# A change to a kernel

A Trainium2 kernel in Tile for eight cores. Each change is traced through the code before it is run; then its result is given, and at the end why.

## The inputs

From the reference program:

~~~python
kernel_name = 'mk_adaln_ffn_d2_seqx_r4_01d0be'
~~~

The reference program's inputs, by name, type and shape, before any split over the cores:

~~~text
x: bfloat16 [16, 256, 256]
cond_1024: bfloat16 [16, 256]
L0_cond_W: bfloat16 [256, 512]
L0_cond_b: bfloat16 [256]
L0_cond_alpha: bfloat16 [256]
L0_ffn_gate_w: bfloat16 [256, 8]
L0_ffn_gate_b: bfloat16 [8]
L0_ffn_w1: bfloat16 [8, 256, 1024]
L0_ffn_b1: bfloat16 [8, 1024]
L0_ffn_w2: bfloat16 [8, 1024, 256]
L0_ffn_b2: bfloat16 [8, 256]
L1_cond_router_w: bfloat16 [8, 256]
L1_cond_router_t_w: bfloat16 [8, 256]
L1_cond_router_bias: bfloat16 [8]
L1_cond_sw1: bfloat16 [512, 256]
L1_cond_sw3: bfloat16 [512, 256]
L1_cond_sw2: bfloat16 [256, 512]
L1_cond_rw1: bfloat16 [8, 128, 256]
L1_cond_rw2: bfloat16 [8, 256, 128]
L1_ffn_w1: bfloat16 [1024, 256]
L1_ffn_b1: bfloat16 [1024]
L1_ffn_w2: bfloat16 [256, 1024]
L1_ffn_b2: bfloat16 [256]
~~~

## The kernel

This version passes the check below. Parts that the changes do not touch are left out, as marked.

~~~python
import concourse.bass as bass
import concourse.tile as tile
from concourse import mybir
from concourse.masks import make_identity
from concourse.libnrt import PhysicalAddress, get_dma_mask_from_physical, logical_to_physical_core_id
BF = mybir.dt.bfloat16
F16 = mybir.dt.float16
F32 = mybir.dt.float32
U32 = mybir.dt.uint32
A = mybir.AluOpType
AF = mybir.ActivationFunctionType
AX = mybir.AxisListType
ET = mybir.EngineType
GROUP = [list(range(8))]
MAGIC = 12582912.0
D = 256
T = 256
NEWTON = 5
def input_shard_spec():
    s = ("core_a", "core_b", "hbm")
    return {"x": (s, None, None), "cond_1024": (s, None)}
def kernel(tc, ins, outs):
    nc = tc.nc
    with tc.sbuf_pool(name="const", bufs=1) as cp:
        K(tc, ins, outs[0], cp).run()
class K:
    def __init__(self, tc, ins, out, cp):
        self.tc, self.nc, self.ins, self.out = tc, tc.nc, ins, out
        self.cp = cp
        nc = tc.nc
        self.V, self.S, self.G, self.PE = nc.vector, nc.scalar, nc.gpsimd, nc.tensor
    def bank(self, shape, dt=F32, name="pt"):
        return self.ps.tile(shape, dt, name=name, tag="b", bufs=self.nb)
    def c(self, shape, dt, name):
        return self.cp.tile(shape, dt, name=name)
    def t(self, shape, dt, name):
        return self.tp.tile(shape, dt, name=name)
    def tc_tile(self, shape, dt, name):
        return self.tp.tile(shape, dt, name=name, bufs=1)
    def run(self):
        with self.tc.sbuf_pool(name="mw", bufs=1) as self.mw:
            self.load()
            self.nb = 2
            with self.tc.psum_pool(name="psh", bufs=1, reuse_waits="tile") as self.ps:
                self.head()
            with self.tc.psum_pool(name="psr", bufs=1, reuse_waits="tile") as self.prt:
                self.route_tiles()
                with self.tc.psum_pool(name="ps0", bufs=1, reuse_waits="tile") as self.ps, self.tc.sbuf_pool(name="rnnp", bufs=1) as self.tp:
                    self.rnn()
                self.nb = 6
                with self.tc.sbuf_pool(name="fall", bufs=1, reuse_waits="tile") as self.tp, self.tc.psum_pool(name="psf", bufs=1, reuse_waits="tile") as self.ps:
                    self.route0()
            with self.tc.sbuf_pool(name="moep", bufs=2, reuse_waits="tile") as self.tp, self.tc.psum_pool(name="ps1", bufs=1, reuse_waits="tile") as self.ps:
                with self.tc.manual_schedule(engines={ET.PE, ET.Activation, ET.DVE, ET.Pool, ET.SP}):
                    self.moe()
        with self.tc.sbuf_pool(name="late", bufs=1, reuse_waits="tile") as self.cp, self.tc.sbuf_pool(name="latet", bufs=3, reuse_waits="tile") as self.tp:
            self.land = self.c([128, 4, 8, D], BF, "land")
            self.pid = self.nc.partition_id()
            self.nb = 4
            with self.tc.psum_pool(name="ps2", bufs=1, reuse_waits="tile") as self.ps:
                with self.tc.manual_schedule(engines={ET.PE, ET.Activation, ET.DVE}):
                    self.cond1()
                    self.quant_x()
                    self.ffn1()
                self.store()
    def load(self):
        nc, ins, c = self.nc, self.ins, self.c
        sy, ac = nc.sync, nc.scalar
        mw = lambda shape, name: self.mw.tile(shape, BF, name=name)
        self.vec0 = c([128, 8], BF, "vec0")
        self.vec = c([90, 128], BF, "vec")
        flat = lambda nm: (ins[nm][:, :].flatten() if len(ins[nm].shape) == 2 else ins[nm][:]).rearrange("(n p) -> n p", p=128)
        col = lambda nm: (ins[nm][:, :].flatten() if len(ins[nm].shape) == 2 else ins[nm][:]).rearrange("(n p) -> p n", p=128)
        with nc.allow_non_contiguous_dma("a few hundred elements, one per partition"):
            sy.dma_start(self.vec0[:, 0:2], col("L0_cond_b"))
            self.brow = c([1, D], BF, "brow")
            ac.dma_start(self.brow[:], ins["L0_cond_b"][None, :])
            ac.dma_start(self.vec0[:, 2:4], col("L0_cond_alpha"))
            ac.dma_start(self.vec0[:, 4:8], col("cond_1024"))
        self.xT = c([128, 2, 512], BF, "xT")
        self.WT = c([128, 4, D], BF, "WT")
        xf = ins["x"][:, :, :].flatten_outer_dims()
        sy.dma_start_transpose(self.WT[:, 2:4], ins["L0_cond_W"][:, D:2 * D])
        sy.dma_start_transpose(self.xT[:, :, 0:T], xf[0:T, :])
        sy.dma_start_transpose(self.xT[:, :, T:2 * T], xf[T:2 * T, :])
        sy.dma_start_transpose(self.WT[:, 0:2], ins["L0_cond_W"][:, 0:D])
        self.ident = c([128, 128], BF, "ident")
        make_identity(nc, self.ident[:])
        r0 = 0
        for nm, n in [("L1_ffn_b1", 8), ("L1_ffn_b2", 2), ("L0_ffn_b1", 64), ("L0_ffn_b2", 16)]:
            nc.gpsimd.dma_start(self.vec[r0:r0 + n, :], flat(nm))
            r0 += n
        self.gw = c([128, 2, 8], BF, "gw")
        sy.dma_start(self.gw[:], ins["L0_ffn_gate_w"][:, :].rearrange("(k p) e -> p k e", p=128))
        self.gb_bc = c([128, 8], BF, "gb_bc")
        sy.dma_start(self.gb_bc[:], ins["L0_ffn_gate_b"][None, :].to_broadcast([128, 8]))
        self.w1s = mw([128, 8, 2, 1024], "w1s")
        self.w2s = mw([128, 8, 8, D], "w2s")
        self.f1 = mw([128, 8, D], "f1")
        self.f2 = mw([128, 2, 1024], "f2")
        for e in range(8):
            if e == 2:
                sy.dma_start(self.f1[:], ins["L1_ffn_w1"][:, :].rearrange("(o p) i -> p o i", p=128))
                sy.dma_start(self.f2[:], ins["L1_ffn_w2"][:, :].rearrange("(o p) i -> p o i", p=128))
            sy.dma_start(self.w1s[:, e], ins["L0_ffn_w1"][e].rearrange("(k p) f -> p k f", p=128))
            sy.dma_start(self.w2s[:, e], ins["L0_ffn_w2"][e].rearrange("(k p) f -> p k f", p=128))
        self.s13T = c([128, 2, 8, 128], BF, "s13T")
        self.s2T = c([128, 4, 2, 128], BF, "s2T")
        self.r1T = c([128, 2, 8, 128], BF, "r1T")
        self.r2T = c([128, 8, 2, 128], BF, "r2T")
        self.f1T = c([128, 8, 2, 128], BF, "f1T")
        self.f2T = c([128, 2, 8, 128], F16, "f2T")
        self.rb_bc = c([128, 8], BF, "rb_bc")
        sy.dma_start(self.rb_bc[:], ins["L1_cond_router_bias"][None, :].to_broadcast([128, 8]))
        self.fb2_bc = c([128, D], BF, "fb2_bc")
        sy.dma_start(self.fb2_bc[:], ins["L1_ffn_b2"][None, :].to_broadcast([128, D]))
        self.rw_tok = c([8, 2, D], BF, "rw_tok")
# ... lines 118 to 125 left out
    def head(self):
        c, V, S, G, PE, ident = self.c, self.V, self.S, self.G, self.PE, self.ident
        self.vecT = c([128, 98], F32, "vecT")
        act0 = c([128, 1], F32, "act0")
# ... lines 130 to 134 left out
        V.memset(self.ones1[:], 1.0)
        pw = self.bank([128, 512], F32, "pw")
        for i in range(9):
            PE.matmul(pw[:], wz[:, 0:128], wz[:], start=True, stop=True)
        self.ident16 = c([128, 128], F16, "ident16")
        V.tensor_copy(self.ident16[:], ident[:])
        self.nid16 = c([128, 128], F16, "nid16")
        V.tensor_scalar(self.nid16[:], ident[:], -1.0, None, op0=A.mult)
        V.tensor_copy(self.vecT[:, 0:8], self.vec0[:])
        vecT = self.vecT
# ... lines 145 to 161 left out
        for s in range(2):
            V.tensor_scalar(self.xc[:, :, s * T:(s + 1) * T], self.xT[:, :, s * T:(s + 1) * T], 6e4, -6e4, op0=A.min, op1=A.max)
        self.dal = c([128, 2, 128], F16, "dal")
        self.dle = c([128, 2, 128], F16, "dle")
        for k in range(2):
            G.tensor_scalar(self.dle[:, k, :], ident[:], self.leak[:, k:k + 1], 0.0, op0=A.mult, op1=A.add)
        for k in range(2):
            G.tensor_scalar(self.dal[:, k, :], ident[:], self.nalpha[:, k:k + 1], 0.0, op0=A.mult, op1=A.add)
        self.Wh16 = c([128, 2, D], F16, "Wh16")
        G.tensor_copy(self.Wh16[:], self.WT[:, 0:2, :])
    def late_consts(self):
        c, V, G, PE, ident = self.c, self.V, self.G, self.PE, self.ident
        self.gw16 = c([128, 2, 8], F16, "gw16")
        G.tensor_copy(self.gw16[:], self.gw[:])
        self.iota8 = c([128, 8], F32, "iota8")
        G.iota(self.iota8[:], pattern=[[1, 8]], base=0, channel_multiplier=0, allow_small_or_imprecise_dtypes=True)
        self.sel8 = c([8, 8, 128], BF, "sel8")
        G.tensor_copy(self.sel8[:], ident[:8, :8].unsqueeze(2).to_broadcast([8, 8, 128]))
        self.ones = c([128, 128], F32, "ones")
        G.memset(self.ones[:], 1.0)
# ... lines 182 to 185 left out
        self.sel16 = c([8, 8, 128], F16, "sel16")
        G.tensor_copy(self.sel16[:], ident[:8, :8].unsqueeze(2).to_broadcast([8, 8, 128]))
        self.iota512 = c([128, 512], F16, "iota512")
        G.iota(self.iota512[:], pattern=[[1, 512]], base=1, channel_multiplier=0, allow_small_or_imprecise_dtypes=True)
        self.iotap = c([128, 8], F32, "iotap")
        G.iota(self.iotap[:], pattern=[[128, 8]], base=1, channel_multiplier=1, allow_small_or_imprecise_dtypes=True)
        self.ones_r = c([1, 128], F32, "ones_r")
        G.memset(self.ones_r[:], 1.0)
        self.identf = c([128, 128], F32, "identf")
        G.tensor_copy(self.identf[:], ident[:])
    def gates(self, s, pg, P):
        PE = self.PE
        for k in range(2):
            ks = slice(k * 128, (k + 1) * 128)
            for j in range(2):
                PE.matmul(pg[:, k, :], self.WT[:, 2 + j, ks], self.xT[:, j, s * T:(s + 1) * T], start=j == 0, stop=P is None and j == 1)
            if P is not None:
                for j in range(2):
                    PE.matmul(pg[:, k, :], self.Wh16[:, j, ks], P[:, j, 1:1 + T], start=False, stop=j == 1)
    def rnn(self):
        V, S, G, PE, t = self.V, self.S, self.G, self.PE, self.t
# ... lines 207 to 209 left out
        LAST = 4
        un = []
        K2 = range(2)
        one = lambda nm: self.ps.tile([128, T], F32, name=nm, tag=nm, bufs=1)
        prs = [one(f"pr{k}") for k in K2]
        pres = [one(f"pe{k}") for k in K2]
        for s in range(2):
# ... lines 217 to 221 left out
            z["pg"] = [one(f"pg{k}") if s else self.prt.tile([128, 512], F32, name=f"pg0{k}", tag=("psr", "ptk")[k], bufs=1) for k in K2]
# ... lines 223 to 225 left out
            un.append(z)
        def xpart(s):
            z = un[s]
            for k in K2:
                PE.matmul(z["pg"][k][:, 0:T], self.brow[:, k * 128:(k + 1) * 128], self.ones1[:], start=True, stop=False, skip_group_check=True)
        def zpart(s, it=0):
            z = un[s]
            for k in K2:
                ks = slice(k * 128, (k + 1) * 128)
                for j in K2:
                    PE.matmul(z["pg"][k][:, 0:T], self.WT[:, 2 + j, ks], self.xT[:, j, s * T:(s + 1) * T], start=it == LAST and j == 0, stop=j == 1, skip_group_check=True)
        def hpart(s, it, js):
            z = un[s]
            src = z["H"] if it in (1, LAST) else z["d"]
            if it:
                for j in js:
                    for k in K2:
                        PE.matmul(z["pg"][k][:, 0:T], self.Wh16[:, j, k * 128:(k + 1) * 128], src[:, j, 1:1 + T], start=False, stop=j == 1, skip_group_check=True)
        def sig(s, it, k):
            z = un[s]
            S.activation(z["g"][:, k, :], z["pg"][k][:, 0:T], AF.Sigmoid, bias=self.b0[:, k:k + 1] if it == LAST else 0.0)
        def mulu(s, it, k):
            z = un[s]
            V.tensor_tensor(z["u"][:, k, :], z["g"][:, k, :], z["x"][:, k, :], A.mult)
            if it == 0:
                V.tensor_tensor(z["u"][:, k, 0:1], z["u"][:, k, 0:1], self.lc[:, s, k:k + 1], A.add)
        def pre(s, it, k):
            z = un[s]
            if not it:
                return
            P = z["H"][:, k, 1:1 + T]
            if it < 3:
                PE.matmul(z["pe"][k][:], self.dle[:, k, :], P, start=True, stop=False)
            else:
                PE.matmul(z["pe"][k][:], id16[:], P, start=True, stop=False)
                PE.matmul(z["pe"][k][:], self.dal[:, k, :], P, start=False, stop=False)
            PE.matmul(z["pe"][k][:], id16[:], z["u"][:, k, :], start=False, stop=True)
        def tanh(s, it, k):
            z = un[s]
            dst = z["HT"] if it == LAST else z["f"]
            S.activation(dst[:, k, :], z["pe"][k][:] if it else z["u"][:, k, :], AF.Tanh)
        def sq(s, it, k):
            z = un[s]
            if it < 3 and k:
                S.activation(z["q"][:, k, :], z["f"][:, k, :], AF.Square)
            elif it < 3:
                V.tensor_tensor(z["q"][:, k, :], z["f"][:, k, :], z["f"][:, k, :], A.mult)
        def mm(s, it):
            z = un[s]
            if it == 3:
                G.tensor_tensor(z["m"][:], z["J"][:], z["H"][:, :, 1:1 + T], A.mult)
        def rpart(s, it, k):
            z = un[s]
            if not it:
                return
            PE.matmul(z["pr"][k][:], nid16[:], z["m"][:, k, :] if it == 3 else z["H"][:, k, 2:2 + T], start=True, stop=False)
            PE.matmul(z["pr"][k][:], id16[:], (z["HT"] if it == LAST else z["f"])[:, k, :], start=False, stop=True)
        def jac(s, it, k):
            z = un[s]
            if it < 3:
                a, b = (self.kleak[:, 2 + k:3 + k], self.kleak[:, k:k + 1]) if it == 0 else (self.nleak[:, k:k + 1], self.leak[:, k:k + 1])
                (G if k and it else V).tensor_scalar(z["J"][:, k, :], z["q"][:, k, :], a, b, op0=A.mult, op1=A.add)
        def scan(s, it, k):
            z = un[s]
            if it == 0:
                V.tensor_tensor_scan(z["H"][:, k, 2:2 + T], z["J"][:, k, :], z["f"][:, k, :], 0.0, op0=A.mult, op1=A.add)
            elif it < 3:
                V.tensor_tensor_scan(z["d"][:, k, 2:2 + T], z["J"][:, k, :], z["pr"][k][:], 0.0, op0=A.mult, op1=A.add)
            else:
                V.tensor_tensor_scan(z["H"][:, k, 2:2 + T], z["J"][:, k, :], z["pr"][k][:], self.vecT[:, 4 + 2 * s + k:5 + 2 * s + k], op0=A.mult, op1=A.add)
        def add(s, it, k):
            z = un[s]
            if it in (1, 2):
                G.tensor_tensor(z["H"][:, k, 2:2 + T], z["H"][:, k, 2:2 + T], z["d"][:, k, 2:2 + T], A.add)
# ... lines 300 to 327 left out
        with self.tc.manual_schedule(engines={ET.PE, ET.Activation, ET.DVE, ET.Pool}):
            xpart(0)
            xpart(1)
            zpart(0)
            zpart(1)
            for i in range(6):
                PE.matmul(prs[0][:], self.wz[:, 0:128], self.xT[:, 0, T:2 * T], start=True, stop=True)
            for s in K2:
                for k in K2:
# ... lines 337 to 349 left out
            self.psr = self.prt.tile([128, 512], F32, name="psr", tag="psr", bufs=1)
            f = (1, LAST)
            def tail_warm(n):
                for i in range(n):
                    PE.matmul(pres[i % 2][:], self.wz[:, 0:128], self.wz[:, 0:T], start=True, stop=True)
            hpart(*f, (1,))
            self.route_logits(0)
# ... lines 357 to 375 left out
            tail_warm(4)
            self.route_mask(1, True)
            self.route_counts()
            self.route_tok(1)
            tail_warm(8)
    def slow_rnn(self):
        V, S, G, PE, t, tc = self.V, self.S, self.G, self.PE, self.tc_tile, self.tc
        H = [t([128, 2, 258], F16, f"sH{s}") for s in range(2)]
        g, u, f, q, d = (t([128, 2, T], F16, f"s{n}") for n in "gufqd")
        J = t([128, 2, T], F16, "sJ")
# ... lines 386 to 388 left out
        def sweep(s, out):
            pg = self.bank([128, 2, T], F32, "spg")
            pre = self.bank([128, 2, T], F32, "spre")
            self.gates(s, pg, H[s])
            for k in range(2):
                S.activation(g[:, k, :], pg[:, k, :], AF.Sigmoid, bias=self.b0[:, k:k + 1])
            V.tensor_tensor(u[:], g[:], self.xc[:, :, s * T:(s + 1) * T], A.mult)
            for k in range(2):
                V.scalar_tensor_tensor(pre[:, k, :], H[s][:, k, 1:1 + T], self.leak[:, k:k + 1], u[:, k, :], op0=A.mult, op1=A.add)
            S.activation(out, pre[:], AF.Tanh)
        with tc.For_i(0, T):
            for s in range(2):
                sweep(s, f[:])
                V.tensor_tensor(q[:], f[:], f[:], A.mult)
                V.tensor_tensor(u[:], f[:], H[s][:, :, 2:2 + T], A.subtract)
                for k in range(2):
                    V.tensor_scalar(J[:, k, :], q[:, k, :], self.nleak[:, k:k + 1], self.leak[:, k:k + 1], op0=A.mult, op1=A.add)
                    V.tensor_tensor_scan(d[:, k, :], J[:, k, :], u[:, k, :], 0.0, op0=A.mult, op1=A.add)
                V.tensor_tensor(H[s][:, :, 2:2 + T], H[s][:, :, 2:2 + T], d[:], A.add)
                V.tensor_scalar(H[s][:, :, 2:2 + T], H[s][:, :, 2:2 + T], 1.0, -1.0, op0=A.min, op1=A.max)
        for s in range(2):
            sweep(s, self.HT[:, :, s * T:(s + 1) * T])
    def absmax(self, i):
        V = self.V
        if i == 0:
            c = self.c
            self.sw1 = c([128, 8], F32, "sw1")
            self.sw2 = c([128, 2], F32, "sw2")
            self.am2 = c([128, 2, 4], F32, "am2")
        if i < 4:
            V.tensor_reduce(self.sw1[:, i * 2:i * 2 + 2], self.f1[:, i * 2:i * 2 + 2], AX.X, A.max, apply_absolute_value=True)
        else:
            i -= 4
            V.tensor_reduce(self.am2[:, i // 2, (i % 2) * 2:(i % 2) * 2 + 2], self.f2[:, i // 2, (i % 2) * 512:(i % 2) * 512 + 512].rearrange("p (a b) -> p a b", a=2), AX.X, A.max, apply_absolute_value=True)
    def scales(self, w):
        V, c = self.V, self.c
        if w == 0:
            self.isw = c([128, 10], F32, "isw")
            sw, isw = self.sw1, self.isw[:, 0:8]
        else:
            V.tensor_reduce(self.sw2[:], self.am2[:], AX.X, A.max)
            sw, isw = self.sw2, self.isw[:, 8:10]
        V.tensor_scalar(sw[:], sw[:], 1e-8, 1.0 / 127.0, op0=A.max, op1=A.mult)
        V.reciprocal(isw, sw[:])
    def quantise(self, i):
        G, isw = self.G, self.isw
        if i == 0:
            self.q1 = self.mw.tile([128, 8, D], BF, name="q1")
            self.q2w = self.mw.tile([128, 2, 1024], F16, name="q2w")
        q1, q2w = self.q1, self.q2w
        qt = self.t([128, 512], F32, "qt")
        if i < 4:
            for j in range(2):
                o = i * 2 + j
                G.tensor_scalar(qt[:, j * D:(j + 1) * D], self.f1[:, o, :], isw[:, o:o + 1], MAGIC, op0=A.mult, op1=A.add)
            G.tensor_scalar(q1[:, i * 2:i * 2 + 2, :].rearrange("p a b -> p (a b)"), qt[:], -MAGIC, 1.0, op0=A.add, op1=A.mult)
        else:
            o = i - 4
            sl = (slice(None), o // 2, slice((o % 2) * 512, (o % 2) * 512 + 512))
            G.tensor_scalar(qt[:], self.f2[sl], isw[:, 8 + o // 2:9 + o // 2], MAGIC, op0=A.mult, op1=A.add)
            G.tensor_scalar(q2w[sl], qt[:], -MAGIC, 1.0, op0=A.add, op1=A.mult)
            if o == 3:
                self.nc.sync.dma_start_transpose(self.f1T[:].rearrange("p a b c -> p (a b) c"), q1[:].rearrange("p a b -> p (a b)"))
                self.nc.sync.dma_start_transpose(self.f2T[:].rearrange("p a b c -> p (a b) c"), q2w[:].rearrange("p a b -> p (a b)"))
    def prep(self):
        c, S, G, PE, ident = self.c, self.S, self.G, self.PE, self.ident
        self.rwT = c([128, 2, 2, 8], BF, "rwT")
        pr = self.bank([128, 4, 8], BF)
        for j in range(2):
            for k in range(2):
                PE.transpose(pr[:, j * 2 + k, :], self.rw_tok[:, j, k * 128:(k + 1) * 128], ident[:8, :8])
        S.copy(self.rwT[:].rearrange("p j k e -> p (j k) e"), pr[:])
        self.condbc = c([128, 4, 128], BF, "condbc")
        G.tensor_copy(self.condbc[:], self.condb[:].rearrange("p s c -> p (s c)").unsqueeze(2).to_broadcast([128, 4, 128]))
    def diagonals(self):
        G, c = self.G, self.c
        self.dg = c([128, 2, 2, 128], F32, "dgs")
        for j in range(2):
            for k in range(2):
                src = self.isw[:, 8 + k:9 + k] if j else self.sw2[:, k:k + 1]
                G.tensor_scalar(self.dg[:, j, k, :], self.identf[:], src, 0.0, op0=A.mult, op1=A.add)
        self.b1s = c([128, 8], F32, "b1s")
        G.tensor_tensor(self.b1s[:], self.vecT[:, 8:16], self.isw[:, 0:8], A.mult)
    def out_scales(self):
        c, S, G, PE = self.c, self.S, self.G, self.PE
        self.swb = c([128, 2, D], F32, "swb")
        pw = self.bank([128, 2, D])
        for j in range(2):
            for k in range(2):
                PE.matmul(pw[:, j, k * 128:(k + 1) * 128], self.ones[:], self.dg[:, j, k, :], start=True, stop=True)
        S.copy(self.swb[:], pw[:])
        self.b2r = c([128, D], F32, "b2r")
        G.tensor_tensor(self.b2r[:], self.swb[:, 1], self.fb2_bc[:], A.mult)
    def top2_tiles(self, tag):
        c = self.c
        return c([128, 4, 8], F32, tag + "mx"), c([128, 4, 8], U32, tag + "ix"), c([128, 4, 8], F32, tag + "ixf"), c([128, 2, 4, 8], F32, tag + "oh")
    def top2(self, scores, tiles):
        V = self.V
        mx, ix, ixf, oh = tiles
        for t in range(4):
            V.max(mx[:, t, :], scores[:, t, :])
        for t in range(4):
            V.max_index(ix[:, t, :], mx[:, t, :], scores[:, t, :])
        V.tensor_copy(ixf[:], ix[:])
        for j in range(2):
            V.tensor_tensor(oh[:, j], self.iota8[:].unsqueeze(1).to_broadcast([128, 4, 8]), ixf[:, :, j:j + 1].to_broadcast([128, 4, 8]), A.is_equal)
        return oh
    def route_tiles(self):
        c = self.c
        self.Htok = c([128, 4, 2, 128], BF, "Htok")
        self.lg = c([128, 4, 8], F32, "lg")
        self.mx = c([128, 4, 8], F32, "amx")
        self.ix = c([128, 4, 8], U32, "aix")
        self.oh = c([128, 2, 4, 8], F32, "aoh")
        self.m = c([128, 4, 8], BF, "m")
        self.rk1 = c([128, 4, 8], F32, "rk1")
        self.okr = c([128, 4], BF, "okr")
        self.ii = c([128, 17], mybir.dt.int32, "ii")
        self.slot_tiles = c([128, 8], F32, "off"), c([128, 4, 8], F32, "pslot"), c([128, 2, 4, 8], F32, "pj"), c([128, 8], F32, "pos")
        self.pos16 = c([128, 8], F16, "pos16")
        self.V.memset(self.slot_tiles[0][:], 0.0)
    def logit_bank(self, s):
        return self.psr[:, s * 64:s * 64 + 16].rearrange("p (t e) -> p t e", t=2)
    def route_logits(self, s):
        pl = self.logit_bank(s)
        for t in range(2):
            for k in range(2):
                self.PE.matmul(pl[:, t, :], self.HT[:, k, (2 * s + t) * 128:(2 * s + t + 1) * 128], self.gw16[:, k, :], start=k == 0, stop=k == 1)
    def route_max(self, s):
        V = self.V
        ts = slice(2 * s, 2 * s + 2)
        V.tensor_tensor(self.lg[:, ts], self.logit_bank(s), self.gb_bc[:].unsqueeze(1).to_broadcast([128, 2, 8]), A.add)
        for t in range(2 * s, 2 * s + 2):
            V.max(self.mx[:, t, :], self.lg[:, t, :])
        for t in range(2 * s, 2 * s + 2):
            V.max_index(self.ix[:, t, :], self.mx[:, t, :], self.lg[:, t, :])
    def converged(self):
        ok = self.okr
        self.V.tensor_scalar(ok[:], self.res[:], 1e-4, None, op0=A.is_le)
        for j in range(4):
            self.PE.matmul(self.psr[:, 448:449], self.onesb[:], ok[:, j:j + 1], start=j == 0, stop=j == 3)
    def route_tok(self, s):
        ts = slice(2 * s, 2 * s + 2)
        pt = self.prt.tile([128, 2, 2, 128], F16, name=f"ptk{s}", tag="ptk", bufs=1)
        for t in range(2):
            for k in range(2):
                tt = s * 2 + t
                self.PE.transpose(pt[:, t, k, :], self.HT[:, k, tt * 128:(tt + 1) * 128], self.ident16[:])
        self.S.copy(self.Htok[:, ts], pt[:])
    def route_mask(self, s, vote=False):
        V = self.V
        ts = slice(2 * s, 2 * s + 2)
        for j in range(2):
            V.tensor_tensor(self.oh[:, j, ts], self.iota8[:].unsqueeze(1).to_broadcast([128, 2, 8]), self.ix[:, ts, j:j + 1].to_broadcast([128, 2, 8]), A.is_equal)
        if vote:
            self.converged()
        V.tensor_tensor(self.m[:, ts], self.oh[:, 0, ts], self.oh[:, 1, ts], A.add)
    def route_counts(self):
        V, PE, m = self.V, self.PE, self.m
        pr = self.psr[:, 256:288].rearrange("p (t e) -> p t e", t=4)
        pc = self.psr[:, 384:392]
        PE.matmul(pr, self.upper[:], m[:], start=True, stop=False, skip_group_check=True)
        for t in range(3):
            PE.matmul(pr[:, t + 1:4, :], self.onesb[:], m[:, t, :].unsqueeze(1).to_broadcast([128, 3 - t, 8]), start=False, stop=t == 2, skip_group_check=True)
        for t in range(4):
            PE.matmul(pc, self.onesb[:], m[:, t, :], start=t == 0, stop=t == 3)
# ... lines 555 to 560 left out
    def route0(self):
        V, S, G, PE, c, nc = self.V, self.S, self.G, self.PE, self.c, self.nc
        _, v = nc.values_load_multi_w_load_instructions(self.ii[0:1, 0:17], min_val=0, max_val=1024, skip_runtime_bounds_check_because="counts of 512 tokens, in order, and of 512 votes")
        with self.tc.If(v[16] < 512):
            self.slow_rnn()
            for s in range(2):
# ... lines 567 to 573 left out
    def slots(self):
        V = self.V
        off, pslot, pj, pos = self.slot_tiles
        V.tensor_tensor(pslot[:], self.rk1[:], off[:].unsqueeze(1).to_broadcast([128, 4, 8]), A.add)
        V.tensor_tensor(pj[:], self.oh[:], pslot[:].unsqueeze(1).to_broadcast([128, 2, 4, 8]), A.mult)
        V.tensor_reduce(pos[:], pj[:].rearrange("p j t e -> p (j t) e"), AX.X, A.add)
        V.tensor_copy(self.pos16[:], pos[:])
    def positions(self):
        S, PE, c = self.S, self.PE, self.c
        pp = self.bank([8, 128], F16)
        PE.transpose(pp[:], self.pos16[:], self.ident16[:])
        self.posT = c([8, 128], F16, "posT")
        S.copy(self.posT[:], pp[:])
    def positions2(self):
        S, PE, c, posT = self.S, self.PE, self.c, self.posT
        self.posbc = c([128, 2, 512], F16, "posbc")
        for j in range(2):
            pb = self.bank([128, 512])
            for t in range(4):
                PE.matmul(pb[:, t * 128:(t + 1) * 128], self.sel16[:, j * 4 + t, :], posT[:], start=True, stop=True)
            S.copy(self.posbc[:, j, :], pb[:])
    def moe(self):
        nc, V, S, G, PE, c = self.nc, self.V, self.S, self.G, self.PE, self.c
        self.x1b = c([128, 2, 512], BF, "x1b")
        yT = [self.tc_tile([128, 1536], BF, f"yT{k}") for k in range(2)]
        py = [self.ps.tile([128, 512], F32, name=f"py{k}", tag=f"y{k}", bufs=1) for k in range(2)]
        OHT = self.OHT = c([128, 8, 512], BF, "OHT")
# ... lines 601 to 603 left out
        E = [dict() for _ in range(8)]
# ... lines 605 to 609 left out
        def width(e, nm):
            eng = {"p": PE, "a": S, "v": V}[nm]
            r = eng.shape_register(e % 4)
            eng.move_shape([r], [[(1, self.cv[e])]])
            E[e][nm] = r
        def dy(e, ap, nm):
            if nm not in E[e]:
                width(e, nm)
            return ap.shape_from_register(E[e][nm])
        def onehot(e, ts):
            if ts[0] == 0:
                E[e]["OH"] = self.t([128, 4, 512], BF, "OH")
            for t in ts:
                V.tensor_scalar(dy(e, E[e]["OH"][:, t, :], "v"), dy(e, self.iota512[:], "v"), self.rk1[:, t, e:e + 1], None, op0=A.is_equal)
        def gather(e):
            xs = E[e]["xs"] = self.t([128, 2, 512], BF, "xs")
            for k in range(2):
                px = self.bank([128, 512])
                for t in range(4):
                    PE.matmul(dy(e, px[:], "p"), self.Htok[:, t, k, :], dy(e, E[e]["OH"][:, t, :], "p"), start=t == 0, stop=t == 3)
                if k and e < 2:
                    S.activation(dy(e, xs[:, k, :], "a"), dy(e, px[:], "a"), AF.Copy)
                else:
                    V.tensor_copy(dy(e, xs[:, k, :], "v"), dy(e, px[:], "v"))
        def up(e, f):
            if f == 0:
                E[e]["h1"] = self.t([128, 8, 512], BF, "h1")
            h1, xs = E[e]["h1"], E[e]["xs"]
            ph = self.bank([128, 512])
            for k in range(2):
                PE.matmul(dy(e, ph[:], "p"), self.w1s[:, e, k, f * 128:(f + 1) * 128], dy(e, xs[:, k, :], "p"), start=k == 0, stop=k == 1)
            bcol = self.vecT[:, 18 + e * 8 + f:19 + e * 8 + f]
            if f not in ((3, 7) if e >= 2 else (4,) if e else ()):
                S.activation(dy(e, h1[:, f, :], "a"), dy(e, ph[:], "a"), AF.Relu, bias=bcol)
            else:
                V.tensor_scalar(dy(e, h1[:, f, :], "v"), dy(e, ph[:], "v"), bcol, 0.0, op0=A.add, op1=A.max)
        def down(e, k):
            for f in range(8):
                PE.matmul(dy(e, py[k][:], "p"), self.w2s[:, e, f, k * 128:(k + 1) * 128], dy(e, E[e]["h1"][:, f, :], "p"), start=f == 0, stop=f == 7)
            bcol, dst = self.vecT[:, 82 + e * 2 + k:83 + e * 2 + k], yT[k][:, bass.ds(self.ov[e], 512)]
            if e < 5:
                ye = yes[k][e % 2]
                if k:
                    V.tensor_scalar(dy(e, ye[:], "v"), dy(e, py[k][:], "v"), bcol, None, op0=A.add)
                else:
                    S.activation(dy(e, ye[:], "a"), dy(e, py[k][:], "a"), AF.Identity, bias=bcol)
                nc.sync.dma_start(dst, ye[:])
            elif k:
                V.tensor_scalar(dst, py[k][:], bcol, None, op0=A.add)
            else:
                S.activation(dst, py[k][:], AF.Identity, bias=bcol)
        def oht(b):
            V.tensor_scalar(OHT[:, b, :], self.posbc[:, 0, :], self.iotap[:, b:b + 1], None, op0=A.is_equal)
            V.tensor_scalar(o2[:, b, :], self.posbc[:, 1, :], self.iotap[:, b:b + 1], None, op0=A.is_equal)
            G.tensor_tensor(OHT[:, b, :], OHT[:, b, :], o2[:, b, :], A.add)
        for k in range(2):
            PE.matmul(py[k][:], self.wz[:, 0:128], self.wz[:], start=True, stop=True)
        onehot(0, range(4))
        gather(0)
        pv = self.bank([128, 90], BF)
        PE.transpose(pv[:], self.vec[:], self.ident[:90, :90])
        S.copy(self.vecT[:, 8:98], pv[:])
        onehot(1, range(4))
        chores = {(0, 5): ((self.slots,),), (2, 5): ((oht, 0),), (2, 7): ((oht, 1),), (3, 5): ((oht, 2),), (3, 7): ((oht, 3),),
                  (4, 5): ((oht, 4),), (4, 7): ((oht, 5),), (5, 5): ((oht, 6),), (5, 7): ((oht, 7),)}
        def chore(e, f):
            for fn, *args in chores.get((e, f), ()):
                fn(*args)
        for e in range(8):
            for f in range(8):
                up(e, f)
                if f == 1 and e < 6:
                    onehot(e + 2, range(4))
                if f == 3:
                    if e < 7:
                        gather(e + 1)
                    if e:
                        down(e - 1, 0)
                if (e, f) == (1, 4):
                    self.positions()
                if (e, f) == (2, 1):
                    self.positions2()
                if f in (1, 5):
                    chore(e, f)
            if e:
                down(e - 1, 1)
            chore(e, 7)
            if e == 5:
                self.prep()
        down(7, 0)
        down(7, 1)
        pa = [[self.bank([128, 256]) for k in range(2)] for h in range(2)]
        for h in range(2):
            for k in range(2):
                PE.matmul(pa[h][k][:], self.ident[:], self.xT[:, k, h * 256:h * 256 + 256], start=True, stop=False)
        for k in range(2):
            for h in range(2):
                pt = self.bank([128, 4, 128], BF)
                for i in range(4):
                    b = h * 4 + i
                    PE.transpose(pt[:, i, :], yT[k][:, b * 128:(b + 1) * 128], self.ident[:])
                (V.tensor_copy if h else S.copy)(ysl[:, h * 4:h * 4 + 4, k, :], pt[:])
        for h in range(2):
            hs = slice(h * 256, h * 256 + 256)
            for k in range(2):
                for b in range(8):
                    PE.matmul(pa[h][k][:], ysl[:, b, k, :], OHT[:, b, hs], start=False, stop=b == 7)
                S.copy(self.x1b[:, k, hs], pa[h][k][:])
        for w in range(2):
            for i in range(4):
                self.absmax(4 * w + i)
            self.scales(w)
            for i in range(4):
                self.quantise(4 * w + i)
        self.diagonals()
    def logits1(self, ts):
        PE, pl = self.PE, self.pl
        for t in ts:
            for k in range(2):
                PE.matmul(pl[:, t, :], self.condbc[:, (t // 2) * 2 + k, :], self.rwT[:, 1, k, :], start=k == 0, stop=False)
            for k in range(2):
                PE.matmul(pl[:, t, :], self.x1b[:, k, t * 128:(t + 1) * 128], self.rwT[:, 0, k, :], start=False, stop=k == 1)
    def route1(self):
        V, S, PE, c = self.V, self.S, self.PE, self.c
        pl = self.pl
        sg = c([128, 4, 8], F32, "sg")
        S.activation(sg[:], pl[:], AF.Tanh, scale=0.5)
        V.tensor_scalar(sg[:], sg[:], 0.5, 0.5, op0=A.mult, op1=A.add)
        sel = c([128, 4, 8], F32, "sel")
        V.tensor_tensor(sel[:], sg[:], self.rb_bc[:].unsqueeze(1).to_broadcast([128, 4, 8]), A.add)
        oh = self.top2(sel, self.top2_tiles("b"))
        m = c([128, 4, 8], F32, "m1")
        V.tensor_tensor(m[:], oh[:, 0], oh[:, 1], A.add)
        ss = c([128, 4, 8], F32, "ss")
        V.tensor_tensor(ss[:], sg[:], m[:], A.mult)
        den = c([128, 4], F32, "den")
        V.tensor_reduce(den[:], ss[:], AX.X, A.add)
        ok = c([128, 4], F32, "ok")
        V.tensor_scalar(ok[:], den[:], 1e-9, None, op0=A.is_gt)
        rec = c([128, 4], F32, "rec")
        V.tensor_scalar(rec[:], den[:], 1e-9, None, op0=A.add)
        half = c([128, 4], F32, "half")
        V.tensor_scalar(half[:], ok[:], -0.5, 0.5, op0=A.mult, op1=A.add)
        V.reciprocal(rec[:], rec[:])
        V.tensor_tensor(rec[:], rec[:], ok[:], A.mult)
        bc = lambda a: a[:].unsqueeze(2).to_broadcast([128, 4, 8])
        V.tensor_tensor(m[:], m[:], bc(half), A.mult)
        V.tensor_tensor(ss[:], ss[:], bc(rec), A.mult)
        self.cb = c([128, 4, 8], BF, "cb")
        V.tensor_tensor(self.cb[:], ss[:], m[:], A.add)
    def spread(self):
        PE = self.PE
        pm = self.ps.tile([8, 512], BF, name="pm", tag="y0", bufs=1)
        for t in range(4):
            PE.transpose(pm[:, t * 128:(t + 1) * 128], self.cb[:, t, :], self.ident[:])
        cT = self.c([8, 512], BF, "cT")
        self.V.tensor_copy(cT[:], pm[:])
        self.wb = self.c([128, 8, 512], BF, "wb")
        nc = self.nc
        dr = nc.dram_tensor("cTd", [8, 512], BF)
        nc.sync.dma_start(dr[:, :], cT[:])
        for j in range(0, 8, 2):
            nc.sync.dma_start(self.wb[:, j:j + 2, :].rearrange("p a b -> p (a b)"), dr[j:j + 2, :].flatten()[None, :].to_broadcast([128, 1024]))
    def warm(self, n):
        pw = self.bank([128, 512])
        for i in range(n):
            self.PE.matmul(pw[:], self.wz[:, 0:128], self.wz[:], start=True, stop=True)
    def step_size(self, mine, tag, floor, before, after):
        V, PE, c, tc = self.V, self.PE, self.c, self.tc
        ev = c([128, 9], F32, tag + "ev")
        self.G.memset(ev[:, 8:9], floor)
        land = ev[:, 0:8].unsqueeze(2)
        with tc.collective(replica_groups=GROUP, shared_outs=[land], sems=1) as cc:
            inc = cc.remote_dma_broadcast_einops(land, mine, remote_sem=cc.sems[0], repeat="R p f -> S p R f")
            later = before()
            cc.wait_inc(cc.sems[0], inc, acquire=[land])
        mx = c([128, 1], F32, tag + "mx")
        V.tensor_reduce(mx[:], ev[:], AX.X, A.max)
        dg = c([128, 128], F32, tag + "dg")
        V.tensor_scalar(dg[:], self.identf[:], mx[:], 1.0 / 255.0, op0=A.mult, op1=A.mult)
        p = self.ps.tile([128, 128], F32, name=tag + "p", tag="m", bufs=2)
        PE.matmul(p[:], self.ones[:], dg[:], start=True, stop=True)
        later = after(later)
        g = c([128, 2], F32, tag + "g")
        V.tensor_reduce(g[:, 0:1], p[:], AX.X, A.max)
        V.reciprocal(g[:, 1:2], g[:, 0:1])
        return g, later
    def rounded(self, dst, src, scale, bias, act, n):
        V, S = self.V, self.S
        h = self.t([128, 512], F16, "h16")
        if act:
            S.activation(h[:], src, AF.Identity, scale=scale, bias=bias)
        else:
            V.tensor_scalar(h[:], src, scale, bias, op0=A.mult, op1=A.add)
        V.tensor_scalar(dst, h[:], 1024.0, 1024.0, op0=A.max, op1=A.subtract)
    def cond1(self):
        V, S, PE, c, t = self.V, self.S, self.PE, self.c, self.t
        x1b = self.x1b
        HS = c([128, 12, 512], BF, "HS")
        gl = c([128, 8, 512], BF, "gl")
        self.k1024 = c([128, 1], F32, "k1024")
        self.G.memset(self.k1024[:], 1024.0)
        self.kmagic = c([128, 1], F32, "kmagic")
        self.G.memset(self.kmagic[:], MAGIC)
        self.ones16 = c([128, 128], F16, "ones16")
        self.G.memset(self.ones16[:], 1.0)
        mx2 = c([128, 2], F32, "mx2")
        self.pl = self.bank([128, 4, 8])
        self.logits1((0, 1))
        first = [self.ps.tile([128, 512], F32, name=f"pf{j}", tag="m", bufs=2) for j in range(2)]
        for h in range(2):
            hs = slice(h * 256, h * 256 + 256)
            for j in range(2):
                for k in range(2):
                    PE.matmul(first[j][:, hs], self.r1T[:, k, j, :], x1b[:, k, hs], start=k == 0, stop=k == 1)
            if h == 0:
                self.logits1((2, 3))
        self.route1()
        order = [8, 9, 10, 11, 0, 1, 2, 3, 4, 5, 6, 7]
        def acc(i, k):
            j = order[i]
            lhsT = self.r2T[:, j, k, :] if j < 8 else self.s2T[:, j - 8, k, :]
            PE.matmul(pys[k][:], lhsT, HS[:, j, :], start=i == 0, stop=i == 11)
        for j in range(8):
            pA = first[j] if j < 2 else self.bank([128, 512])
            for k in range(2 if j >= 2 else 0):
                PE.matmul(pA[:], self.r1T[:, k, j, :], x1b[:, k, :], start=k == 0, stop=k == 1)
            S.activation(gl[:, j, :], pA[:], AF.Gelu)
        pys = [self.ps.tile([128, 512], F32, name=f"py{k}", tag=f"y{k}", bufs=1) for k in range(2)]
        for j in range(4):
            pA = self.ps.tile([128, 512], F32, name="pA", tag="m", bufs=2)
            pB = self.bank([128, 512])
            for k in range(2):
                PE.matmul(pA[:], self.s13T[:, k, j, :], x1b[:, k, :], start=k == 0, stop=k == 1)
            for k in range(2):
                PE.matmul(pB[:], self.s13T[:, k, 4 + j, :], x1b[:, k, :], start=k == 0, stop=k == 1)
            a = self.t([128, 512], BF, f"act{j}")
            S.activation(a[:], pA[:], AF.Silu)
            if j == 0:
                self.spread()
            V.tensor_tensor(HS[:, 8 + j, :], pB[:], a[:], A.mult)
            if j >= 2:
                for k in range(2):
                    acc(j - 2, k)
        for j in range(8):
            V.tensor_tensor(HS[:, j, :], gl[:, j, :], self.wb[:, j, :], A.mult)
        for i in range(2, 8):
            for k in range(2):
                acc(i, k)
        for k in range(2):
            for i in range(8, 12):
                acc(i, k)
            V.tensor_reduce(mx2[:, k:k + 1], pys[k][:], AX.X, A.max)
        mx1 = c([128, 1], F32, "mx1")
        V.tensor_reduce(mx1[:], mx2[:], AX.X, A.max)
        self.mx1, self.pys = mx1, pys
        self.x1s = c([128, 4, D], F32, "x1s")
    def quant_x(self):
        V, S, PE, c, t = self.V, self.S, self.PE, self.c, self.t
        def before():
            self.out_scales()
            return self.tokens(0)
        def after(px):
            self.x1scale(0, px)
            px = self.tokens(1)
            self.warm(3)
            return px
        self.c0, px = self.step_size(self.mx1[:], "ga", 3e-8, before, after)
        self.qx = c([128, 2, 512], BF, "qx")
        for k in range(2):
            self.rounded(self.qx[:, k, :], self.pys[k][:], self.c0[:, 1:2], self.k1024[:] if k else 1024.0, k == 1, k)
        S.copy(self.x1s[:, 1], px[:])
        self.G.tensor_tensor(self.x1s[:, 1], self.x1s[:, 1], self.swb[:, 1], A.mult)
    def tokens(self, i):
        PE = self.PE
        px = self.bank([128, D])
        tt = slice(i * 128, (i + 1) * 128)
        for k in range(2):
            PE.matmul(px[:, k * 128:(k + 1) * 128], self.xT[:, k, tt], self.ident[:], start=k == 0, stop=False, skip_group_check=True)
        for b in range(8):
            PE.matmul(px[:], self.OHT[:, b, tt], self.ysl[:, b].rearrange("p k d -> p (k d)"), start=False, stop=b == 7, skip_group_check=True)
        return px
    def x1scale(self, i, px):
        self.V.tensor_tensor(self.x1s[:, i], px[:], self.swb[:, 1], A.mult)
    def ffn1(self):
        V, S, G, PE, c, t = self.V, self.S, self.G, self.PE, self.c, self.t
        hs = c([128, 8, 512], F32, "hs")
        h16 = c([128, 8, 512], F16, "hh")
        hm = c([128, 8], F32, "hm")
        c1 = c([128, 8], F32, "c1")
        rb1 = c([128, 8], F32, "rb1")
        G.tensor_scalar(c1[:], self.sw1[:], self.c0[:, 0:1], 1.0 / 3.0, op0=A.mult, op1=A.mult)
        G.tensor_scalar(rb1[:], self.b1s[:], self.c0[:, 1:2], 3.0, op0=A.mult, op1=A.mult)
        G.tensor_scalar(rb1[:], rb1[:], MAGIC, MAGIC, op0=A.add, op1=A.subtract)
        G.tensor_tensor(rb1[:], rb1[:], c1[:], A.mult)
        for o in range(8):
            p = self.bank([128, 512]) if o < 4 else self.ps.tile([128, 512], F32, name=f"ph{o}", tag="m", bufs=2) if o < 6 else self.ps.tile([128, 512], F32, name=f"ph{o}", tag=f"y{o - 6}", bufs=1)
            for k in range(2):
                PE.matmul(p[:], self.f1T[:, o, k, :], self.qx[:, k, :], start=k == 0, stop=k == 1)
            V.tensor_reduce(hm[:, o:o + 1], p[:], AX.X, A.max)
            S.activation(hs[:, o, :], p[:], AF.Relu, scale=c1[:, o:o + 1], bias=rb1[:, o:o + 1])
        V.tensor_tensor(hm[:], hm[:], c1[:], A.mult)
        V.tensor_tensor(hm[:], hm[:], rb1[:], A.add)
        mx2 = c([128, 1], F32, "mxh")
        V.tensor_reduce(mx2[:], hm[:], AX.X, A.max)
        mc = c([128, D], F32, "mc")
        def before():
            px = [self.tokens(i) for i in (2, 3)]
            self.x1scale(2, px[0])
            pc = self.bank([128, D])
            for j in range(8):
                PE.matmul(pc[:], self.ones16[:], self.f2T[:, :, j, :], start=j == 0, stop=j == 7)
            S.activation(mc[:], pc[:], AF.Identity, scale=1024.0, bias=self.kmagic[:])
            return px[1]
        def after(px):
            self.x1scale(3, px)
            self.warm(4)
        s2c, _ = self.step_size(mx2[:], "gb", 1e-8, before, after)
        bb = c([128, D], F32, "bb")
        G.tensor_scalar(bb[:], self.b2r[:], s2c[:, 1:2], MAGIC, op0=A.mult, op1=A.add)
        po = [self.bank([128, D]) for i in range(4)]
        def quant(cs):
            V.tensor_scalar(h16[:, 4:8, cs], hs[:, 4:8, cs], s2c[:, 1:2], 1024.0, op0=A.mult, op1=A.add)
            S.activation(h16[:, 0:4, cs], hs[:, 0:4, cs], AF.Identity, scale=s2c[:, 1:2], bias=self.k1024[:])
        def down(i):
            for n, j in enumerate((4, 5, 6, 7, 0, 1, 2, 3)):
                PE.matmul(po[i][:], h16[:, j, i * 128:(i + 1) * 128], self.f2T[:, :, j, :], start=n == 0, stop=n == 7)
        def emit(i):
            tm = t([128, D], F32, "tmo")
            V.scalar_tensor_tensor(tm[:], po[i][:], s2c[:, 0:1], self.x1s[:, i], op0=A.mult, op1=A.add)
            V.tensor_tensor(self.land[:, i, 0], tm[:], self.swb[:, 0], A.mult)
        quant(slice(0, 128))
        quant(slice(128, 256))
        V.tensor_tensor(bb[:], bb[:], mc[:], A.subtract)
        V.tensor_scalar(bb[:], bb[:], s2c[:, 0:1], None, op0=A.mult)
        quant(slice(256, 512))
        for i in range(4):
            G.tensor_tensor(self.x1s[:, i], self.x1s[:, i], bb[:], A.add)
            down(i)
            emit(i)
    def store(self):
# ... lines 951 to 953 left out
        for h in range(3):
            nc.sync.dma_start(ov[:, 0, h, :], land[:, h, 0], cond=isroot)
        with tc.collective(replica_groups=GROUP, shared_outs=[land[:, h, 1:8] for h in range(4)], sems=4) as cc:
            for arm in tc.SwitchCoreId([ET.Pool]):
                me = arm.logical % 8
                root = arm.logical - me
                phys = logical_to_physical_core_id(root, arm.node_id_4, trn_type="TRN2")
                pa = PhysicalAddress.from_phys(phys, node_id=arm.node_id_4)
                if me:
                    for h in range(4):
                        cc.remote_dma(land[:, h, me], land[:, h, 0], remote_sem=cc.sems[h], pid=pa.pnc, routing_id=pa.rid,
                                      dma_engine_mask=get_dma_mask_from_physical(arm.pa.phys, phys))
                else:
                    cc.wait_entry_barrier(synchronizes=[land[:, h, 1:8] for h in range(4)])
# ... lines 968 to 973 left out
            for h in range(4):
                r0 = 1 if h < 3 else 0
                (nc.sync if h % 2 else nc.scalar).dma_start(ov[:, r0:, h, :], land[:, h, r0:], cond=isroot)
~~~

## The check

Each version is built for the chip and then run in the instruction-level simulator with its race detector on. The run must end, and the outputs must be finite and agree with the reference within bounds. A version can fail by a data race, a semaphore race, a deadlock, NaN or inf, wrong values, a read of memory that it has not written, or a refusal by the build. The simulator fills memory that was never written with NaN and refuses most reads of bytes that still belong to an earlier tile. Tile gives a tile its slot at its first write; tiles of one tag take their slots in the order in which the code first writes them, while other ready work may be reordered; a deadlock over slots is found when the kernel is built.

## Change 1, to the kernel above

~~~diff
--- before.py
+++ after.py
@@ -58,7 +58,7 @@
             self.pid = self.nc.partition_id()
             self.nb = 4
             with self.tc.psum_pool(name="ps2", bufs=1, reuse_waits="tile") as self.ps:
-                with self.tc.manual_schedule(engines={ET.PE, ET.Activation, ET.DVE}):
+                with self.tc.manual_schedule(engines={ET.PE, ET.Activation, ET.DVE, ET.SP}):
                     self.cond1()
                     self.quant_x()
                     self.ffn1()
@@ -447,9 +447,6 @@
             sl = (slice(None), o // 2, slice((o % 2) * 512, (o % 2) * 512 + 512))
             G.tensor_scalar(qt[:], self.f2[sl], isw[:, 8 + o // 2:9 + o // 2], MAGIC, op0=A.mult, op1=A.add)
             G.tensor_scalar(q2w[sl], qt[:], -MAGIC, 1.0, op0=A.add, op1=A.mult)
-            if o == 3:
-                self.nc.sync.dma_start_transpose(self.f1T[:].rearrange("p a b c -> p (a b) c"), q1[:].rearrange("p a b -> p (a b)"))
-                self.nc.sync.dma_start_transpose(self.f2T[:].rearrange("p a b c -> p (a b) c"), q2w[:].rearrange("p a b -> p (a b)"))
     def prep(self):
         c, S, G, PE, ident = self.c, self.S, self.G, self.PE, self.ident
         self.rwT = c([128, 2, 2, 8], BF, "rwT")
@@ -698,11 +695,16 @@
                 self.prep()
         down(7, 0)
         down(7, 1)
-        pa = [[self.bank([128, 256]) for k in range(2)] for h in range(2)]
-        for h in range(2):
-            for k in range(2):
-                PE.matmul(pa[h][k][:], self.ident[:], self.xT[:, k, h * 256:h * 256 + 256], start=True, stop=False)
+        pa = [[self.bank([128, 256]) for k in range(2)], []]
+        def xpart(h, k):
+            PE.matmul(pa[h][k][:], self.ident[:], self.xT[:, k, h * 256:h * 256 + 256], start=True, stop=False)
         for k in range(2):
+            xpart(0, k)
+        for k in range(2):
+            if k:
+                for i in range(2):
+                    pa[1].append(self.ps.tile([128, 256], F32, name=f"pa1{i}", tag=f"y{i}", bufs=1))
+                    xpart(1, i)
             for h in range(2):
                 pt = self.bank([128, 4, 128], BF)
                 for i in range(4):
@@ -770,6 +772,8 @@
         nc.sync.dma_start(dr[:, :], cT[:])
         for j in range(0, 8, 2):
             nc.sync.dma_start(self.wb[:, j:j + 2, :].rearrange("p a b -> p (a b)"), dr[j:j + 2, :].flatten()[None, :].to_broadcast([128, 1024]))
+        for wT, q in ((self.f1T, self.q1), (self.f2T, self.q2w)):
+            nc.sync.dma_start_transpose(wT[:].rearrange("p a b c -> p (a b) c"), q[:].rearrange("p a b -> p (a b)"))
     def warm(self, n):
         pw = self.bank([128, 512])
         for i in range(n):
@@ -814,9 +818,9 @@
         self.ones16 = c([128, 128], F16, "ones16")
         self.G.memset(self.ones16[:], 1.0)
         mx2 = c([128, 2], F32, "mx2")
-        self.pl = self.bank([128, 4, 8])
+        self.pl = self.ps.tile([128, 4, 8], F32, name="pl", tag="y1", bufs=1)
+        first = [self.ps.tile([128, 512], F32, name=f"pf{j}", tag="m", bufs=2) for j in range(2)]
         self.logits1((0, 1))
-        first = [self.ps.tile([128, 512], F32, name=f"pf{j}", tag="m", bufs=2) for j in range(2)]
         for h in range(2):
             hs = slice(h * 256, h * 256 + 256)
             for j in range(2):
~~~

### Trace

1. The diff, hunk by hunk.
 - `run`: `ET.SP` joins the engines whose order is fixed during `cond1`, `quant_x` and `ffn1`.
 - `quantise`: the two `dma_start_transpose` calls from `q1` and `q2w` into `f1T` and `f2T` go away.
 - `moe`: `pa[1]` moves from tag `b` to tags `y0` and `y1`, and its first matmuls come after the `k=0` transposes.
 - `spread`: the two transposes reappear after the `wb` loads, reading `self.q1` and `self.q2w`.
 - `cond1`: `pl` moves from tag `b` to `y1`, and `first` is created before `logits1((0, 1))`.

2. SP order in the late block. The SP instructions inside it are the store of `cT` to `dr`, four loads of `wb`, and two transposes. The first needs `cT`, which is written by `self.V.tensor_copy(cT[:], pm[:])`. That comes from the PE transposes of `cb`, which `route1` finishes earlier in the V order. The four loads read `dr` after the store. Does fixing this order make SP wait on something behind it? Nothing in the printed SP sequence feeds an earlier member of it, so the order has no cycle of its own.

3. PSUM in `moe`. Slots are six for `b`, one for `y0` and one for `y1`, eight banks in all. Formerly four `pa` tiles and two rotating `pt` slots used `b`. Now `pa[0]` holds two and four are left for `pt`. There are four `pt` tiles: (k,h) = (0,0), (0,1), (1,0), (1,1), so each can have its own slot.
 The new `pa1{i}` on `y{i}` must follow `py[i]`. The last readers of `py` are in `down(7, k)`: S's `S.activation(dst, py[k][:], AF.Identity, bias=bcol)` for k=0 and V's `V.tensor_scalar(dst, py[k][:], bcol, None, op0=A.add)` for k=1. Does either stand behind an instruction that needs `pa1`? No: both precede the `pt` copies on their engines, and the `pa1` reads follow later. PE therefore obtains both banks.

4. Accumulation in `pa[1]`. `xpart(1, 0)` writes y0 and `xpart(1, 1)` writes y1, each `start=True, stop=False`. The eight adding matmuls for (h=1, k) use `start=False`, ending at b=7. Could another group clear those bits in between? The Trainium skill's PSUM page says that a starting matmul clears its whole bank on the quadrants written; here each `pa1` owns its bank, and the (1,0) and (1,1) transposes go to `pt` banks of tag `b`. The list is also filled by name in time: at k=1 the loop appends i=0 and then i=1, before `pa[h][k]` is indexed with h=1. This place closes.

5. PSUM in `cond1`. `b` has four slots, `m` two, `y0` and `y1` one each: eight banks. On `y1` the users in code order are `pl`, `pys[1]` and then `ph7`. `pl` is written by both `logits1` calls and read by `S.activation(sg[:], pl[:], AF.Tanh, scale=0.5)`, ahead of the Gelus on S. `pys[1]` is first written by `acc(0, 1)` at j=2 of the Silu loop, well after that Tanh. On `y0` the order is `pm`, `pys[0]`, `ph6`; `pm` is read into `cT` at j=0. The `m` order of `pf0`, `pf1`, then the four `pA` tiles is unchanged by the earlier creation. No slot cycle appears here.

6. Who writes the sources of the moved transposes? `quantise` at i=0 has `self.q1 = self.mw.tile([128, 8, D], BF, name="q1")` and the same for `q2w`. Calls 0 to 3 fill two rows of `q1` each, covering rows 0 to 7. Calls 4 to 7 fill the halves of `q2w`, rows 0 and 1. Attribute names and shapes match: `q1` flattens to 2048 columns, sixteen blocks of 128, which is `f1T`'s 8 by 2; `q2w` likewise gives 2 by 8. Both are 2-byte, issued from SP, with SBUF destinations. Operand rules raise nothing.

7. Do those bytes still belong to `q1` and `q2w` at the read? They come from pool `mw`, opened by `with self.tc.sbuf_pool(name="mw", bufs=1) as self.mw:`. That block encloses `load`, `head`, `rnn`, `route0` and `moe`, and ends with `moe`. `late` and `latet` are opened at the indentation of that `with`, so after its exit. `spread` runs from `cond1`, inside the later block. Formerly both transposes were issued in `quantise` with o=3, inside `moe` and inside `mw`. Now both reads come through names whose pool has ended.

8. What occupies the released space? `mw` per partition: w1s 32768, w2s 32768, f1 4096, f2 4096, q1 4096, q2w 4096, in all 81920 bytes, beside `moep`. The late pools include `land` 16384, `HS` 12288, `gl` 8192, `wb` 8192, `x1s` 4096, `hs` 16384, `hh` 8192, `qx` 2048 and smaller ones, plus three-deep `act` and `h16` tiles. This is comparable to all of `mw`. Before SP reaches the transposes, `gl`, the routing tiles, `cT` and `wb` are written. Whether one covers `q1` exactly depends on addresses not printed.

9. Could a dependence keep the tiles alive? If a release waited for the late transposes, a late tile placed on `q1` and needed for `cb` or `cT` would wait for a transpose that waits for `cT`: a cycle. If the release stands at the end of the pool, the transposes read bytes handed to late tiles or to none. No line reopens `mw`, copies `q1` into `cp`, or rewrites the bytes under a live name. `f1T` and `f2T`, themselves from the `const` pool, remain valid destinations, so only the sources are at fault.

10. Consequence. `ffn1` multiplies by `f1T` and `f2T`, so these reads matter to the output. The PSUM moves and the SP order close. The read of tiles after their pool has ended is the fault met first, in every run through `spread`. The expected form is an invalid read of memory no longer holding those tiles. A cycle at the build, or a refusal of the stale tile there, is the next candidate; survival would need untouched addresses and a tolerant checker.

Verdict before the run: it reads memory that it has not written, or goes out of bounds (chance of passing: 7 in 100).

### Result

The version deadlocked.

~~~text
concourse.bass_interp.DeadlockException: Deadlock detected!
Tile pt_1778 (needed by I-1779, InstMatmult from kernel.py::840) is waiting for a slot of tag 'b' of pool 'ps2' (bufs=4); all of that tag's slots are held by pt_1762, pt_1766, pt_1770, pt_1774.
If the tiles on a line above must be live at the same time, raise bufs= for their tag or give some of them another tag.
Core 0, ins I-1666, BassTilePoolBoundary (release boundary of pool mw) from kernel.py::41 deadlocked waiting for instruction I-1809, InstDmaTransposeAnt from kernel.py::776 to complete in instruction I-1666
Core 0, ins I-1666, BassTilePoolBoundary (release boundary of pool mw) from kernel.py::41 deadlocked waiting for instruction I-1810, InstDmaTransposeAnt from kernel.py::776 to complete in instruction I-1666
Core 0, ins I-1666, BassTilePoolBoundary (release boundary of pool mw) from kernel.py::41 deadlocked waiting for instruction I-4484, BassTileRelease from test.py::541 to start in instruction I-1666
Core 0, ins I-1666, BassTilePoolBoundary (release boundary of pool mw) from kernel.py::41 deadlocked waiting for instruction I-4483, BassTileRelease from test.py::541 to start in instruction I-1666
Core 0, ins I-1667, BassTilePoolBoundary (alloc boundary of pool late) from kernel.py::56 deadlocked waiting for instruction I-1666, BassTilePoolBoundary (release boundary of pool mw) from kernel.py::41 to start in instruction I-1667
Core 0, ins I-1689, InstMemset from kernel.py::815 deadlocked waiting for instruction I-1667, BassTilePoolBoundary (alloc boundary of pool late) from kernel.py::56 to complete in instruction I-1689
Core 0, ins I-1691, InstMemset from kernel.py::817 deadlocked waiting for instruction I-1667, BassTilePoolBoundary (alloc boundary of pool late) from kernel.py::56 to complete in instruction I-1691
[cut]
~~~

## Trying a fix

Step 9 found this cycle: release boundary I-1666 of `mw` waits for transposes I-1809 and I-1810, while I-1667 holds `late`, needed for `cT` ahead of them on SP. The `pt_1778` line follows from blocked `gl`; the message is cut. `q1` and `q2w` need a pool outliving `spread`: `const`.

~~~diff
--- before.py
+++ after.py
@@ -434,6 +434,6 @@
         G, isw = self.G, self.isw
         if i == 0:
-            self.q1 = self.mw.tile([128, 8, D], BF, name="q1")
-            self.q2w = self.mw.tile([128, 2, 1024], F16, name="q2w")
+            self.q1 = self.c([128, 8, D], BF, "q1")
+            self.q2w = self.c([128, 2, 1024], F16, "q2w")
         q1, q2w = self.q1, self.q2w
         qt = self.t([128, 512], F32, "qt")
~~~

During `moe`, `self.cp` is still the `const` pool, so both sources outlive the late transposes and `mw` can end before `late` opens. The total in `moe` stays equal: 8192 bytes per partition move between pools. The late phase gains 8192 bytes, but it no longer holds the rest of `mw` or `moep`, so space should suffice. The remaining risk is a second fault in the fixed SP order or between the transposes and the remote broadcast, which seems small. Chance of passing: 88 in 100.

The patched version passed the check.

The run confirms that the cycle is gone with `ET.SP` and the late transposes kept; the patched version was not run on a chip. The patch cures the fault. It gives up 8192 bytes per partition, held by `const` after `moe`. Another place, untested, is `spread`: the transposes written ahead of the store of `cT`. The link from `pt_1778` to `gl` was inferred, and the PSUM moves were not tested alone. The printed part of the message does not say what the two transposes wait for: that they stand behind the store of `cT` is read from `spread` and the added `ET.SP`.

## Why change 1 failed

The message shows the deciding rule at work: the release of a pool waits for the last readers of its tiles, and a pool allocated later on its bytes waits for that release. A fixed SP order then closes the loop when such a reader stands behind a store from the later pool. Before the change, both transposes were issued in `quantise`, with no late tile ahead of them, so `mw` could end first.

On a chip. The build stops while the instructions are being ordered, so no program exists and nothing reaches a chip.

The trace in hindsight. Step 2 failed: "Nothing in the printed SP sequence feeds an earlier member of it, so the order has no cycle of its own." It checked data only. The transposes feed the store of `cT` through the release of `mw`, since `cT` lies in a pool opened after `mw` ends.

Step 9 wrote the right cycle down, "a late tile placed on `q1` and needed for `cb` or `cT` would wait for a transpose that waits for `cT`", but left it a conditional and never tied it to `ET.SP`. It also asked for a late tile placed on `q1`, which is not needed, since the boundary holds back all of `late`. Step 10 then ranked the stale read first, "in every run through `spread`". The message shows the release standing behind these very readers, so their bytes are not handed on before the reads. Step 7 places the reads correctly in the text, but what it suggests, that the bytes no longer belong to `q1` and `q2w`, is false. So is step 10's ranking. Step 10's "The PSUM moves and the SP order close" repeats the error of step 2 for the SP order.

Step 8's comparison of sizes is idle, as the message shows `late` waiting on the boundary as a whole. The added `ET.SP`, read with the two `with` blocks in `run` and the order inside `spread`, gave the cycle before the run.

To carry over. When a read of an earlier pool's tile moves past that pool's end, treat the pool's release as waiting for it, and check whether a fixed engine order, or any other dependence, puts that read behind an instruction needing a tile of a pool allocated on its bytes after the release.
